# A change to a kernel

A Trainium2 kernel in raw Bass. Each change is traced through the code before it is run; then its result is given, and at the end why.

## The inputs

From the reference program:

~~~python
kernel_name = 'mk_seq_postln_d1_jaxref_r4_79ec0b'
_drawn_inputs = setup_inputs
def setup_inputs(seed: int=0):
    np.random.seed(seed)
    _w = jnp.asarray
    def _L0_attn_setup():
        import jax, jax.numpy as jnp
        import numpy as np
        H = 16
        DK = 128
        DV = 128
        M = 64
        EPS = 1e-05
        CLAMP = 32.0
        ROPE_BASE = 10000.0
        def _rope(x, cos, sin):
            x1, x2 = jnp.split(x, 2, axis=-1)
            return jnp.concatenate([x1 * cos - x2 * sin, x2 * cos + x1 * sin], axis=-1)
        key = jax.random.key(seed)
        ks = jax.random.split(key, 9)
        B, T, D = (1, 512, 512)
        sc = 0.02
        return {'hidden_states': jax.random.normal(ks[0], (B, T, D), jnp.float32), 'Wq': jax.random.normal(ks[1], (H * DK, D), jnp.float32) * sc, 'Wk': jax.random.normal(ks[2], (H * DK, D), jnp.float32) * sc, 'Wv': jax.random.normal(ks[3], (H * DV, D), jnp.float32) * sc, 'Wg': jax.random.normal(ks[4], (H * DV, D), jnp.float32) * sc, 'Wo': jax.random.normal(ks[5], (D, H * DV), jnp.float32) * sc, 'Ws1': jax.random.normal(ks[6], (16, D), jnp.float32) * sc, 'Ws2': jax.random.normal(ks[7], (H * M, 16), jnp.float32) * sc, 'bs2': jnp.zeros((H * M,), jnp.float32), 'g_norm_weight': jnp.ones((DV,), jnp.float32)}
    _L0_attn_in = _L0_attn_setup()
    def _L0_ffn_setup():
        import jax, jax.numpy as jnp
        import numpy as np
        key = jax.random.key(seed)
        k1, k2, k3, k4 = jax.random.split(key, 4)
        B, S, D_IN, D_OUT = (4, 1024, 512, 512)
        x = jax.random.normal(k1, (B, S, D_IN), dtype=jnp.float32)
        weight = jax.random.normal(k2, (D_OUT, D_IN), dtype=jnp.float32) * 0.02
        scale_weight = jax.random.uniform(k3, (D_OUT,), dtype=jnp.float32, minval=0.5, maxval=1.5)
        bias = jax.random.normal(k4, (D_OUT,), dtype=jnp.float32) * 0.02
        return {'x': x, 'weight': weight, 'scale_weight': scale_weight, 'bias': bias}
    _L0_ffn_in = _L0_ffn_setup()
    _d = {'L0_attn_hidden_states': _L0_attn_in['hidden_states'], 'L0_attn_Wq': _L0_attn_in['Wq'], 'L0_attn_Wk': _L0_attn_in['Wk'], 'L0_attn_Wv': _L0_attn_in['Wv'], 'L0_attn_Wg': _L0_attn_in['Wg'], 'L0_attn_Wo': _L0_attn_in['Wo'], 'L0_attn_Ws1': _L0_attn_in['Ws1'], 'L0_attn_Ws2': _L0_attn_in['Ws2'], 'L0_attn_bs2': _L0_attn_in['bs2'], 'L0_attn_g_norm_weight': _L0_attn_in['g_norm_weight'], 'L0_ffn_weight': _L0_ffn_in['weight'], 'L0_ffn_scale_weight': _L0_ffn_in['scale_weight'], 'L0_ffn_bias': _L0_ffn_in['bias']}
    _x0 = _d['L0_attn_hidden_states']
    _d['L0_attn_hidden_states'] = jax.random.normal(jax.random.fold_in(jax.random.key(seed), 1), (4, 512, 512), dtype=_x0.dtype)
    del _x0
    return _d
def setup_inputs(seed=0):
    import zlib
    import numpy as np
    out = dict(_drawn_inputs(seed))
    spreads = {'L0_attn_bs2': (0.0, 0.8), 'L0_attn_g_norm_weight': (1.0, 0.2)}
    factors = {'L0_attn_Wq': 8.0,
     'L0_attn_Wk': 8.0,
     'L0_attn_Ws1': 8.0,
     'L0_attn_Ws2': 8.0,
     'L0_ffn_bias': 3.39}
    for name, (base, spread) in spreads.items():
        noise = np.random.default_rng([zlib.crc32(name.encode()), seed]).standard_normal(out[name].shape)
        drawn = base * np.exp(spread * noise) if base else spread * noise
        out[name] = jnp.asarray(drawn.astype(out[name].dtype))
    for name, factor in factors.items():
        out[name] = (out[name] * factor).astype(out[name].dtype)
    return out
~~~

## The kernel

This version passes the check below. Parts that the changes do not touch are left out, as marked.

~~~python
from contextlib import ExitStack
import concourse.bass as bass
from concourse import mybir
P = 128
BATCH, T, D = 4, 512, 512
HEADS, DK, DV, M = 16, 128, 128, 64
RANK = 16
HG = 4
GROUPS = HEADS // HG
CB = T // P
CHUNKS = BATCH * CB
STEPS = GROUPS * CHUNKS
KT = D // P
F = HG * DK
H = HG * M
CLAMP, EPS = 32.0, 1e-5
SCALE = DK ** -0.5
WQ, WK, WV, WG, WO = range(5)
F32 = mybir.dt.float32
F32R = mybir.dt.float32r
ALU = mybir.AluOpType
ACT = mybir.ActivationFunctionType
AX = mybir.AxisListType
SMALL = {}
# ... lines 25 to 28 left out
SMALL_COLS = SMALL["ws2"][1]
TABLE_COLS = SMALL["ws2"][0]
def gated_slot_attention_block(nc, hs_cols, hs_rows, w_groups, ws1, small_in, ffn_w, ffn_scale, ffn_bias, out):
    with ExitStack() as ctx:
        def sb(name, cols, dt=F32):
            return ctx.enter_context(nc.sbuf_tensor(name, [P, cols], dt))
        def bank(name):
            return ctx.enter_context(nc.psum_tensor(name, [P, 512], F32))
        def sem(name):
            return ctx.enter_context(nc.semaphore(name))
        x_dram = nc.dram_tensor("x_scratch", (1 + CHUNKS + STEPS, P, D), F32, kind="Internal").ap()
        s_dram = nc.dram_tensor("s_scratch", (P, H), F32, kind="Internal").ap()
        o_dram, k_dram = [nc.dram_tensor(n, (P, F), F32, kind="Internal").ap() for n in ("o_scratch", "k_scratch")]
# ... lines 42 to 46 left out
        wf_hi, wf_lo = w_hi[WQ], w_lo[WQ]
# ... lines 48 to 57 left out
        u_rounded, u_scaled = sb("u_rounded", 2 * P, F32R), sb("u_scaled", 2 * P)
        u_all = sb("u_all", CHUNKS * P, F32R)
        masked, w2_and_sq = [sb(n, F)[:, :] for n in ("masked", "w2_and_sq")]
        gate = [sb(f"gate{s}", F)[:, :] for s in range(2)]
# ... lines 62 to 86 left out
        bank_wo = ctx.enter_context(nc.psum_tensor("bank_wo", [P, 1024], F32))
# ... lines 88 to 91 left out
        def w2_of(h):
            start = 512 * (h % 2) + P * (h // 2)
            return bank_wo[:, start:start + P]
        def o_of(h):
            start = 512 * (h % 2) + H + P * (h // 2)
            return bank_wo[:, start:start + P]
        def okT_of(h):
            rows, at = slice(64 * (h % 2), 64 * (h % 2) + 64), H + P * (h // 2)
            return bank_wo[rows, at:at + P]
        def paired(bank_half):
            return bank_wo[:, :].rearrange("p (e k r x) -> p e k r x", e=2, k=2, x=P)[:, :, bank_half, :, :]
        def by_parity(ap):
            return ap.rearrange("p (r e x) -> p e r x", e=2, x=P)
        LAST = 4
        bias_row = rope_b
        def quarters(t):
            return [t[:, D * s:D * s + D] for s in range(LAST)]
        x_row, x1, x1T_hi, x1T_lo = [quarters(t) for t in (w_raw[1], w_raw[0], w_hi[2], w_lo[2])]
        x1_bias, y_row, z = [[t[:, :] for t in four] for four in (
            (qT[0][:, 0:D], kv[0][:, 0:D], kv[1][:, 0:D], qT[0][:, D:2 * D]), (kT[0][:, 0:D], kv[0][:, D:2 * D], kv[1][:, D:2 * D], w2_and_sq), (gate[0], gate[1], masked, rope_a))]
        banks_T, banks_ffn = (bank_c, bank_e, bank_a, bank_s), (bank_qv, bank_kg, bank_t, bank_o)
        def bank_g(n):
            return bank_qv if n == 2 else bank_kg
        FIRST, SECOND = 0, 1
        STATS, MEAN_VAR, VAR_EPS, NEG_MEAN, RSTD, SHIFT, ROWS = range(7)
        norms = []
        for name in ("first", "second"):
            four = [sb(f"{name}_norm{s}", 12) for s in range(LAST)]
            norms.append([[t[:, a:z] for t in four] for a, z in ((0, 6), (6, 8), (8, 9), (9, 10), (10, 11), (11, 12))])
        const_in, ws1_in, ws2_in, scale_in = sem("const_in"), sem("ws1_in"), sem("ws2_in"), sem("scale_in")
        part_in = [sem(f"part_in{s}") for s in range(2)]
        first_in = [[sem(f"first_in{m}_{k}") for k in range(KT)] for m in range(4)]
        first_hs_in = sem("first_hs_in")
        first_hi_made, first_lo_made = sem("first_hi_made"), sem("first_lo_made")
        stored = [sem(f"stored{s}") for s in range(2)]
        hs_in = [sem(f"hs_in{s}") for s in range(2)]
        w_in = [sem(f"w_in{s}") for s in range(2)]
        halves_set, ones_set, ws2_made = sem("halves_set"), sem("ones_set"), sem("ws2_made")
        u_mm, u_hi_made, u_made = sem("u_mm"), sem("u_hi_made"), sem("u_made")
        ws1_hi_made, ws1_lo_made = sem("ws1_hi_made"), sem("ws1_lo_made")
        hs_hi_made, hs_lo_made = sem("hs_hi_made"), sem("hs_lo_made")
        w_hi_made, wq_lo_made, wk_lo_made, wv_lo_made, wg_lo_made, wo_hi_made, wo_lo_made = [
            sem(n) for n in ("w_hi_made", "wq_lo_made", "wk_lo_made", "wv_lo_made", "wg_lo_made", "wo_hi_made",
                             "wo_lo_made")]
        q_mm, k_mm, v_mm, g_mm, s_mm, out_mm = [sem(n) for n in ("q_mm", "k_mm", "v_mm", "g_mm", "s_mm", "out_mm")]
        a_mm, okT_mm, w2_mm, o_mm, states_mm, sT_mm = [
            sem(n) for n in ("a_mm", "okT_mm", "w2_mm", "o_mm", "states_mm", "sT_mm")]
        enzT_made = sem("enzT_made")
        s_blocks_made, s_blocks_out, s1_in = [sem(n) for n in ("s_blocks_made", "s_blocks_out", "s1_in")]
        pT_mm, ok_mm, oT_mm, s1_mm = [sem(n) for n in ("pT_mm", "ok_mm", "oT_mm", "s1_mm")]
        s1_made, k_states_made = sem("s1_made"), sem("k_states_made")
# ... lines 143 to 155 left out
        bias_in, wf_scaled_made, wf_hi_made, wf_lo_made = [
            sem(n) for n in ("bias_in", "wf_scaled_made", "wf_hi_made", "wf_lo_made")]
        x_in = [sem(f"x_in{s}") for s in range(LAST)]
        z_out = [sem(f"z_out{s}") for s in range(LAST)]
        norm_sems = [[sem(f"{name}_{what}_made") for what in
                      ("stats", "mean_var", "var_eps", "neg_mean", "rstd", "shift", "rows")]
                     for name in ("first", "second")]
        biased_made, x1T_mm, x1T_hi_made, x1T_lo_made, ffn_mm, y_made = [
            sem(n) for n in ("biased_made", "x1T_mm", "x1T_hi_made", "x1T_lo_made", "ffn_mm", "y_made")]
        LOOP_STORES = [STEPS // 2, STEPS // 2]
        def parts_of(j):
            return (j + 1) // 2
        def has_state(c):
            return c < CB - 1
        def blocks(ap):
            return ap.rearrange("p (h b x) -> p h b x", h=HG, x=32)
        def blocks_first(ap):
            return ap.rearrange("p (b h x) -> p h b x", h=HG, x=32)
        def of_chunk(pair, j):
            buffer, e = pair_of(j)
            return pair[buffer][:, :].rearrange("p (h e t) -> p h e t", h=HG, e=2)[:, :, e, :]
        def both_of(slot, h):
            return kv[slot].rearrange("p (e a h x) -> p h e a x", e=2, a=4, x=32)[:, h, :, :, :]
        def v_of(slot, h):
            return both_of(slot, h)[:, 1, :, :]
        def done(u, c, ahead=0):
            return u * CB + (c + 1 + ahead)
        def carried(u, c):
            return u * (CB - 1) + (c + 1)
        def all_steps_in_line(body):
            for u in range(GROUPS * BATCH):
                g, b = divmod(u, BATCH)
                last = b == BATCH - 1
                changes = last and g < GROUPS - 1
                for c in range(CB):
                    body(u, g, b, c, changes, CB if changes or not last else CB - 1 - c)
        SLOT = {WQ: 1, WK: 0, WV: 1, WG: 0, WO: 0}
        def wo_in(g):
            return g * 3 + 1
        def s1_on_pe(i):
            return i == 1 or i + 1 == STEPS
        def k_after_p(b, c, last):
            return c == 1 and (last or b == 0)
        def state_no(n):
            return (n - 1) // CB * (CB - 1) + (n - 1) % CB + 1
        def next_raw_in(m, g):
            return g * 3 + (2 if m == WK else 3) if m in (WK, WG) else g * 2 + (1 if m == WQ else 2)
# ... lines 203 to 208 left out
        def first_cols(k):
            return slice(F * k, F * k + F)
        FFN_RAW_IN = 2 * GROUPS - 1
        def pair_of(j):
            return (j - 1) // 2 % 2, (j - 1) % 2
        def in_pair(pair, j):
            buffer, e = pair_of(j)
            return pair[buffer][:, :].rearrange("p (k e t) -> p k e t", e=2, t=P)[:, :, e, :]
        def esT_of(n, r):
            buffer, e = pair_of(n)
            at = 2 * P * r + P * e
            return esT[buffer][:, at:at + P]
        def tiles_of(ap):
            return ap.rearrange("p (k t) -> p k t", t=P)
        def ws1_of(which):
            return ws1_split[:, :].rearrange("p (k e x) -> p k e x", e=2, x=64)[:, :, which, :]
        def ws1_tiles():
            return ws1_raw[:, :].rearrange("p (k x) -> p k x", x=64)
        def has_low_rank(i):
            return i % 2 == 1 and i + 3 <= CHUNKS
        def hs_loaded(j):
            return 16 * ((j - 1) // 2 + (1 if j % 2 == 0 else 0))
        def half_of(n):
            return (n - 1) // 2, (n - 1) % 2
        def per_block(ap):
            return ap.rearrange("p (h a x) -> p h a x", h=HG, x=32)
        def turned_blocks(ap):
            return ap.rearrange("p (a h x) -> p h a x", h=HG, x=32)
        def per_head(ap, n=HG):
            return ap.rearrange("p (h x) -> p h x", h=n)
        def over_heads(ap, n=HG):
            return ap.unsqueeze(1).broadcast_to([P, n, ap.shape[1]])
        def over_columns(ap, n):
            return ap.unsqueeze(2).broadcast_to([P, ap.shape[1], n])
        def last_phase(eng, lag_max, tick, begin=LAST, before=LAST, after={}):
            for t in range(begin, before):
                tick(t, t % LAST)
                if t in after:
                    after[t]()
            with eng.Fori(before // LAST, CHUNKS // LAST) as r:
                for s in range(LAST):
                    tick(r * LAST + s, s)
            for t in range(CHUNKS, CHUNKS + lag_max):
                tick(t, t % LAST)
        def staged(t, s, lag):
            return t - lag, (s - lag) % LAST, not isinstance(t, int) or 0 <= t - lag < CHUNKS
        def state_of(t, which):
            return t[:, :].rearrange("p (r e x) -> p r e x", e=2, x=P)[:, :, which, :]
        block = ctx.enter_context(nc.Block())
        @block.sync
        def _(sp):
            def load_hs(slot, chunk):
                sp.dma_start(hs_raw[slot][:, :], hs_cols[chunk]).then_inc(hs_in[slot], 16)
            def load_x(slot, row):
                sp.dma_start(part[slot][:, :], row).then_inc(part_in[slot], 16)
            def load_w(m, g):
                sp.dma_start(w_raw[SLOT[m]][:, :], w_groups[g, m]).then_inc(w_in[SLOT[m]], 16)
            def load_first(m, k):
                sp.dma_start(first_raw[m][k], w_groups[0, m][:, first_cols(k)]).then_inc(first_in[m][k], 16)
# ... lines 268 to 290 left out
            def load_row(j, s):
                sp.dma_start(x_row[s], x_dram[j + (1 + STEPS)]).then_inc(x_in[s], 16)
            def row_free(j):
                sp.wait_ge(norm_sems[FIRST][ROWS], j + (1 - LAST))
            def store_part(j):
                sp.wait_ge(part_made, j)
                sp.dma_start(x_dram[j + CHUNKS], part[j % 2][:, :]).then_inc(stored[j % 2], 16)
            def by_block(dram, a):
                return dram.rearrange("(b r) (a x) -> a r b x", r=32, x=P)[a]
            def rows_of_block(t, a):
                return t[32 * a:32 * a + 32, :].rearrange("r (b x) -> r b x", x=P)
            def store_o(j):
                sp.wait_ge(o_blocks_made, j)
                for a in range(4):
                    sp.dma_start(by_block(o_dram, a), rows_of_block(o_blocks, a)).then_inc(o_blocks_out, 16)
            def load_o(j):
                sp.wait_ge(o_blocks_out, 64 * j)
                sp.dma_start(oT_raw, o_dram).then_inc(oT_in, 16)
            def store_k(n):
                sp.wait_ge(k_blocks_made, n)
                if n > 1:
                    sp.wait_ge(k_in, 16 * (n - 1))
                for a in range(4):
                    sp.dma_start(by_block(k_dram, a), rows_of_block(k_blocks, a)).then_inc(k_blocks_out, 16)
            def load_k(n, slot):
                sp.wait_ge(k_blocks_out, 64 * n)
                sp.dma_start(kv[slot][:, 0:F], k_dram).then_inc(k_in, 16)
            def store_s(n):
                sp.wait_ge(s_blocks_made, n)
                if n > 1:
                    sp.wait_ge(s1_in, 32 * (n - 1))
                for s in range(4):
                    sp.dma_start(s_dram.rearrange("(b r) (s y) -> s r b y", r=32, s=4)[s],
                                 masked[32 * s:32 * s + 32, 0:H].rearrange("r (b y) -> r b y", b=4)
                                 ).then_inc(s_blocks_out, 16)
            def load_s(n):
                sp.wait_ge(s_blocks_out, 64 * n)
                for h in range(2):
                    sp.dma_start(s1[:, P * h:P * h + P].rearrange("p (s x) -> p s x", x=32),
                                 s_dram.rearrange("p (s h x) -> p h s x", h=2, x=32)[:, h]).then_inc(s1_in, 16)
            def step(u, g, b, c, last, left):
# ... lines 332 to 335 left out
                if left == 1:
                    sp.wait_ge(wf_hi_made, 1)
                    sp.wait_ge(wf_lo_made, 1)
                    for j in range(LAST):
                        load_row(j, j)
                if not left:
# ... lines 342 to 344 left out
                if i + 4 <= STEPS:
                    sp.wait_ge(hs_hi_made, i + 2)
                    sp.wait_ge(hs_lo_made, i + 2)
                    load_hs(c % 2, (i + 3) % CHUNKS)
                if c == 0 and last:
                    load_w(WQ, g + 1)
# ... lines 351 to 366 left out
                if i > 2:
                    sp.wait_ge(stored[i % 2], parts_of(i - 2) * 16)
                load_x(i % 2, hs_rows[i - 1] if i <= CHUNKS else x_dram[i])
                if c == 3 and last:
                    sp.wait_ge(wg_lo_made, g + 1)
# ... lines 372 to 374 left out
                    store_s(carried(u, c) - 1)
                if k_last:
                    load_s(carried(u, c) - 1)
                if left and c != CB - 2:
                    store_k(state_no(i + 1))
                if s_here and not k_last:
                    load_s(carried(u, c) - 1)
                if left and c != CB - 2:
                    load_k(state_no(i + 1), (c + 1) % 2)
            all_steps_in_line(step)
            for j in range(LAST, 2 * LAST):
                row_free(j)
                load_row(j, j % LAST)
            store_part(STEPS - 1)
            store_part(STEPS)
            for s in range(2):
                sp.wait_ge(stored[s], 16 * LOOP_STORES[s])
            with sp.Fori(2, CHUNKS // LAST) as r:
                for s in range(LAST):
                    row_free(r * LAST + s)
                    load_row(r * LAST + s, s)
            for s in range(LAST):
                sp.wait_ge(z_out[s], 16 * CHUNKS // LAST)
        @block.gpsimd
        def _(pool):
            pool.memset(minus_half[:, :], -0.5).then_inc(halves_set, 1)
            pool.memset(ones[:, :], 1.0).then_inc(ones_set, 1)
            def hs_split(j):
                raw = hs_first if j == 1 else hs_raw[(j - 1) % 2]
                pool.wait_ge(hs_hi_made, j)
                pool.tensor_tensor(in_pair(hs_lo, j), tiles_of(raw[:, :]),
                                   in_pair(hs_hi, j).bitcast(F32), ALU.subtract).then_inc(hs_lo_made, 1)
            def q_sum(n, parts=ropes):
                pair, half = half_of(n)
                pool.wait_ge(q_turned, n)
                pool.tensor_tensor(qT[pair % 2][:, F * half:F * half + F], parts[0], parts[1], ALU.add
                                   ).then_inc(q_summed, 1)
            def k_sum(n, parts=ropes):
                pair, half = half_of(n)
                pool.wait_ge(k_turned, n)
                pool.tensor_tensor(kT[pair % 2][:, F * half:F * half + F], parts[0], parts[1], ALU.add
                                   ).then_inc(k_summed, 1)
            def low_part(m, n, made, sums):
                pool.wait_ge(cumsT_made, 2 * sums)
                pool.wait_ge(w_hi_made, n)
                for k in range(KT):
                    cols = slice(F * k, F * k + F)
                    piece = pool.tensor_tensor(w_lo[m][:, cols], w_raw[SLOT[m]][:, cols], w_hi[m][:, cols].bitcast(F32),
                                               ALU.subtract)
                piece.then_inc(made, 1)
            def scale_ffn(sums):
                pool.wait_ge(cumsT_made, 2 * sums)
                pool.wait_ge(w_in[1], 16 * FFN_RAW_IN)
                pool.wait_ge(scale_in, 16)
                for k in range(KT):
                    cols = slice(D * k, D * k + D)
                    pool.tensor_tensor(w_raw[1][:, cols], w_raw[1][:, cols], scale_row[:, :], ALU.mult
                                       ).then_inc(wf_scaled_made, 1)
            def split_ffn(sums):
                pool.wait_ge(cumsT_made, 2 * sums)
                pool.wait_ge(wf_hi_made, 1)
                for k in range(KT):
                    cols = slice(D * k, D * k + D)
                    piece = pool.tensor_tensor(wf_lo[:, cols], w_raw[1][:, cols], wf_hi[:, cols].bitcast(F32), ALU.subtract)
                piece.then_inc(wf_lo_made, 1)
            hs_split(1)
# ... lines 441 to 448 left out
            def tick(t, s):
                j, slot, there = staged(t, s, 2)
                if there:
                    pool.wait_ge(norm_sems[FIRST][ROWS], j + 1)
                    pool.tensor_tensor(x1_bias[slot], x1[slot], bias_row[:, :], ALU.add).then_inc(biased_made, 1)
                for which, lag in ((FIRST, 0), (SECOND, 4)):
                    j, slot, there = staged(t, s, lag)
                    if there:
                        var_eps, rstd = norms[which][VAR_EPS][slot], norms[which][RSTD][slot]
                        pool.wait_ge(norm_sems[which][VAR_EPS], j + 1)
                        pool.tensor_tensor(rstd[:, :], var_eps[:, :], minus_half[:, 0:1], ALU.pow
                                           ).then_inc(norm_sems[which][RSTD], 1)
            def o_norm(j):
                pool.wait_ge(o_gated_made, j)
                pool.wait_ge(var_made, j)
                pool.tensor_tensor(rms[:, :], var[:, :], minus_half[:, :], ALU.pow).then_inc(rms_made, 1)
                pool.wait_ge(rms_made, j)
                pool.tensor_tensor(per_head(o_gated[:, :]), per_head(o_gated[:, :]), over_columns(rms[:, :], DV),
                                   ALU.mult).then_inc(o_norm_made, 1)
            def step(u, g, b, c, last, left):
                if done(u, c) > 1:
# ... lines 470 to 499 left out
        def _(act):
            def copy(dst, src, scale=1.0):
                return act.activation(dst, src, ACT.Copy, scale=scale)
            def u_hi(n, chunks=1):
                act.wait_ge(u_mm, n)
                if n > chunks:
                    act.wait_ge(u_made, n - chunks)
                cols = slice(0, P * chunks)
                act.activation(u_rounded[:, cols], u_acc[:, cols], ACT.Identity, bias=one_row
                               ).then_inc(u_hi_made, chunks)
                copy(u_scaled[:, cols], u_acc[:, cols], u_of_own).then_inc(u_hi_made, chunks)
            def ws2_hi(a, b):
                copy(ws2_low[:, a:b], ws2_raw[:, a:b]).then_inc(ws2_made, 1)
                copy(ws2_raw[:, a:b], ws2_raw[:, a:b], w_of_own).then_inc(ws2_made, 1)
            def first_hi(m):
                for k in range(KT):
                    act.wait_ge(first_in[m][k], 16)
                    copy(w_hi[m][:, first_cols(k)], first_raw[m][k]).then_inc(first_hi_made, 1)
            def w_split(m, loads):
                act.wait_ge(w_in[SLOT[m]], 16 * loads)
                copy(w_hi[m][:, :], w_raw[SLOT[m]][:, :]).then_inc(w_hi_made, 1)
            def first_hs_split():
                act.wait_ge(first_hs_in, 16)
                copy(in_pair(hs_hi, 1), tiles_of(hs_first[:, :])).then_inc(hs_hi_made, 1)
            def hs_split(j):
                act.wait_ge(hs_in[(j - 1) % 2], hs_loaded(j))
                copy(in_pair(hs_hi, j), tiles_of(hs_raw[(j - 1) % 2][:, :])).then_inc(hs_hi_made, 1)
            def exp_s(slot, n):
                act.wait_ge(s_clipped, n)
                act.activation(es[slot][:, :], s_clip[:, :], ACT.Exp).then_inc(es_made, 1)
            def exp_sT(pair):
                turned = esT[pair % 2][:, :]
                act.wait_ge(sT_clipped, pair + 1)
                act.activation(turned, turned, ACT.Exp).then_inc(esT_made, 1)
            def all_v(slot):
                return kv[slot].rearrange("p (e a h x) -> p e h a x", e=2, a=4, x=32)[:, 1, :, :, :]
            def from_bank(dst, src, wait, n, made):
                act.wait_ge(wait, n)
                copy(dst, src).then_inc(made, 1)
# ... lines 539 to 560 left out
            from_bank(all_v(1), per_block(bank_c[:, :]), v_mm, 2, v_made)
            ws2_hi(H, GROUPS * H)
            def rows(which, j, slot, src, dst):
                neg_mean, rstd, shift = [norms[which][k][slot] for k in (NEG_MEAN, RSTD, SHIFT)]
                act.wait_ge(norm_sems[which][RSTD], j + 1)
                act.activation(shift[:, :], neg_mean[:, :], ACT.Copy, scale=rstd[:, 0:1]
                               ).then_inc(norm_sems[which][SHIFT], 1)
                act.wait_ge(norm_sems[which][SHIFT], j + 1)
                act.activation(dst, src, ACT.Identity, bias=shift[:, 0:1], scale=rstd[:, 0:1]
                               ).then_inc(norm_sems[which][ROWS], 1)
            def turned_x1(j, slot):
                act.wait_ge(x1T_mm, j + 1)
                copy(x1T_hi[slot], banks_T[slot][:, :]).then_inc(x1T_hi_made, 1)
            def tick(t, s, turn=True):
                j, slot, there = staged(t, s, 1)
                if there and turn:
                    turned_x1(j, slot)
                j, slot, there = staged(t, s, 0)
                if there:
                    rows(FIRST, j, slot, x_row[slot], x1[slot])
                j, slot, there = staged(t, s, 4)
                if there:
                    if not isinstance(j, int) or j >= LAST:
                        act.wait_ge(z_out[slot], (j - slot) * (16 // LAST))
                    rows(SECOND, j, slot, y_row[slot], z[slot])
                    act.wait_ge(norm_sems[SECOND][ROWS], j + 1)
                    act.dma_start(out[j], z[slot]).then_inc(z_out[slot], 16)
            def step(u, g, b, c, last, left):
                i, n = done(u, c), done(u, c, 1)
                if c % 2 and i + 4 <= STEPS:
                    hs_split(i + 3)
                if not left:
                    turned_x1(0, 0)
                if has_low_rank(i):
                    u_hi(i + 3, 2)
                if c == 1 and b == 0:
                    if g:
                        act.wait_ge(out_mm, i - 2)
                    act.wait_ge(w_in[0], wo_in(g) * 16)
                    copy(wo_hi[:, :], w_raw[0][:, :], gn).then_inc(wo_hi_made, 1)
                if last and c == 1:
                    act.wait_ge(q_mm, i + 2)
                    w_split(WQ, next_raw_in(WQ, g))
                if left == CB - 2:
                    act.wait_ge(wf_scaled_made, KT)
                    act.wait_ge(q_mm, STEPS)
                    copy(wf_hi[:, :], w_raw[1][:, :]).then_inc(wf_hi_made, 1)
                if last and c == 1:
                    act.wait_ge(k_mm, i + 2)
                    w_split(WK, next_raw_in(WK, g))
                def k_states():
                    from_bank(state_of(states, 0), state_of(bank_c, 0), states_mm, carried(u, c), k_states_made)
# ... lines 613 to 618 left out
                def round_oT():
                    if i == 2:
                        act.wait_ge(ws2_made, 6)
                    if i > 2:
                        act.wait_ge(out_mm, i - 2)
                    if i > 1:
                        from_bank(per_block(oT_hi), turned_blocks(oT_raw), oT_in, 16 * (i - 1), oT_hi_made)
# ... lines 626 to 646 left out
                if has_state(c):
                    if i == 1:
                        k_states()
                    if s1_on_pe(i):
                        from_bank(s1[:, :], s1_acc, s1_mm, 1 if i == 1 else 2, s1_made)
                    act.wait_ge(w2_mm, i)
                    copy(state_of(states, 1), state_of(bank_c, 1)).then_inc(states_made, 1)
# ... lines 654 to 668 left out
        def _(dve):
            def minus_hi(dst, src, hi):
                return dve.tensor_tensor(dst, src, hi.bitcast(F32), ALU.subtract)
            def u_lo(n, chunks=1):
                dve.wait_ge(u_hi_made, 2 * n)
                cols = slice(0, P * chunks)
                dve.scalar_tensor_tensor(u_all[:, P * (n - chunks):P * n], u_rounded[:, cols].bitcast(F32), u_of_hi,
                                         u_scaled[:, cols], ALU.mult, ALU.add).then_inc(u_made, chunks)
            def ws2_lo(a, b, n):
                dve.wait_ge(ws2_made, n)
                dve.scalar_tensor_tensor(ws2_part[:, a:b], ws2_low[:, a:b].bitcast(F32), w_of_hi,
                                         ws2_raw[:, a:b], ALU.mult, ALU.add).then_inc(ws2_made, 1)
            def first_lo(m, begin=0, end=KT):
                for k in range(begin, end):
                    dve.wait_ge(first_hi_made, KT * m + k + 1)
                    minus_hi(w_lo[m][:, first_cols(k)], first_raw[m][k], w_hi[m][:, first_cols(k)]
                             ).then_inc(first_lo_made, 1)
            def rotate(n, bank_in, turned, parts):
                pair, _ = half_of(n)
                at = slice(2 * P * (pair % 2), 2 * P * (pair % 2) + 2 * P)
                two_heads = "p (h t) -> p h t"
                dve.tensor_tensor(parts[0].rearrange(two_heads, h=2), bank_in[:, :].rearrange(two_heads, h=2),
                                  over_heads(cos_t[:, at], 2), ALU.mult)
                for to, off in ((slice(0, 64), slice(64, P)), (slice(64, P), slice(0, 64))):
                    last = dve.tensor_tensor(parts[1][to, :].rearrange(two_heads, h=2),
                                             bank_in[off, :].rearrange(two_heads, h=2),
                                             sin_t[to, at].unsqueeze(1).broadcast_to([64, 2, 2 * P]), ALU.mult)
                last.then_inc(turned, 1)
            def rotate_q(n, bank_in, summed, before, parts=ropes):
                dve.wait_ge(q_mm, n)
                if before:
                    dve.wait_ge(summed, before)
                rotate(n, bank_in, q_turned, parts)
            def rotate_k(n, bank_in, summed, before, parts=ropes):
                dve.wait_ge(k_mm, n)
                dve.wait_ge(summed, before)
                rotate(n, bank_in, k_turned, parts)
            def low_half(m, n, made, half):
                dve.wait_ge(w_hi_made, n)
                cols = slice(KT * F // 2 * half, KT * F // 2 * (half + 1))
                part_made = minus_hi(w_lo[m][:, cols], w_raw[SLOT[m]][:, cols], w_hi[m][:, cols])
                if half:
                    part_made.then_inc(made, 1)
            def wo_low_half(g, half):
                dve.wait_ge(wo_hi_made, g + 1)
                cols = slice(HG * D // 2 * half, HG * D // 2 * (half + 1))
                dve.scalar_tensor_tensor(wo_lo[:, cols], w_raw[0][:, cols], gn, wo_hi[:, cols].bitcast(F32),
                                         ALU.mult, ALU.subtract).then_inc(wo_lo_made, 1)
            def lo(dst, src, hi, hi_made, n, made):
                dve.wait_ge(hi_made, n)
                minus_hi(dst, src, hi).then_inc(made, 1)
            def clip(n):
                dve.wait_ge(s_mm, n)
                dve.tensor_scalar(s_clip[:, :], slots_acc, CLAMP, -CLAMP, ALU.min, ALU.max).then_inc(s_clipped, 1)
            def clip_turned(pair):
                dve.wait_ge(sT_mm, pair + 1)
                dve.tensor_scalar(esT[pair % 2][:, :], bank_e[:, :], CLAMP, -CLAMP, ALU.min, ALU.max
                                  ).then_inc(sT_clipped, 1)
            def make_gate(slot, n):
                dve.wait_ge(th_made, n)
                dve.scalar_tensor_tensor(gate[slot][:, :], gate[slot][:, :], 1.0, bank_g(n)[:, :], ALU.add, ALU.mult
                                         ).then_inc(gate_made, 1)
            def sum_es(slot, n, first):
                dve.wait_ge(esT_made, (n - 1) // 2 + 1)
                if first and n == 1:
                    dve.wait_ge(ones_set, 1)
                for r in range(2):
                    initial = 0.0 if first else cumsT[1 - slot][:, P * r + P - 1:P * r + P]
                    cols = slice(P * r, P * r + P)
                    dve.tensor_tensor_scan(cumsT[slot][:, cols], ones[:, :], esT_of(n, r), initial, ALU.mult, ALU.add
                                           ).then_inc(cumsT_made, 1)
            def invert_sums(slot, n):
                dve.wait_ge(cumsT_made, 2 * n)
                dve.reciprocal(enzT[:, :], cumsT[slot][:, :]).then_inc(enzT_made, 1)
            def mask_a(n):
                dve.wait_ge(a_mm, n)
                dve.tensor_tensor(per_head(masked[:, :]), per_head(bank_a[:, :]), over_heads(keep), ALU.mult
                                  ).then_inc(a_masked, 1)
            def add_part(j, bank_out):
                dve.wait_ge(out_mm, j)
                dve.wait_ge(part_in[j % 2], parts_of(j) * 16)
                dve.tensor_tensor(part[j % 2][:, :], bank_out[:, :], part[j % 2][:, :], ALU.add
                                  ).then_inc(part_made, 1)
            def turn_k_blocks(j, n):
                dve.wait_ge(k_summed, 2 * ((j - 1) // 2) + 2)
                if n > 1:
                    dve.wait_ge(k_blocks_out, 64 * (n - 1))
                dve.transpose(blocks_first(k_blocks[:, :]),
                              of_chunk(kT, j).rearrange("p h (b x) -> p h b x", x=32)).then_inc(k_blocks_made, 1)
            def turn_s_blocks(n):
                dve.wait_ge(k_states_made, n + 1)
                if n > 1:
                    dve.wait_ge(s_blocks_out, 64 * (n - 1))
                dve.transpose(masked[:, 0:H].rearrange("p (b h x) -> p h b x", b=4, x=32),
                              state_of(states, 0).rearrange("p h (b x) -> p h b x", x=32)).then_inc(s_blocks_made, 1)
            def turn_blocks(j):
                dve.wait_ge(o_norm_made, j)
                if j == 1:
                    dve.wait_ge(ws2_made, 6)
                if j > 1:
                    dve.wait_ge(o_blocks_out, 64 * (j - 1))
                dve.transpose(blocks_first(o_blocks), blocks(o_gated[:, :])).then_inc(o_blocks_made, 1)
            def mask_w2(n):
                dve.wait_ge(w2_mm, n)
                dve.tensor_tensor(by_parity(w2_and_sq), paired(0),
                                  keep.unsqueeze(1).unsqueeze(1).broadcast_to([P, 2, 2, P]), ALU.mult
                                  ).then_inc(w2_masked, 1)
            first_lo(WQ)
# ... lines 777 to 788 left out
            dve.wait_ge(ws1_hi_made, 1)
            minus_hi(ws1_of(1), ws1_tiles(), ws1_of(0)).then_inc(ws1_lo_made, 1)
            sum_es(0, 1, True)
            make_gate(0, 1)
            invert_sums(0, 1)
            mask_a(1)
            turn_k_blocks(1, 1)
            first_lo(WG)
            def stats(which, slot, row):
                dve.bn_stats(norms[which][STATS][slot][:, :], row).then_inc(norm_sems[which][STATS], 1)
            def mean_var(which, slot):
                dve.bn_aggr(norms[which][MEAN_VAR][slot][:, :], norms[which][STATS][slot][:, :]
                            ).then_inc(norm_sems[which][MEAN_VAR], 1)
            def norm_factors(which, j, slot):
                moments, var_eps, neg_mean = [norms[which][k][slot] for k in (MEAN_VAR, VAR_EPS, NEG_MEAN)]
                dve.wait_ge(norm_sems[which][MEAN_VAR], j + 1)
                dve.tensor_scalar(neg_mean[:, :], moments[:, 0:1], -1.0, None, ALU.mult)
                dve.tensor_scalar(var_eps[:, :], moments[:, 1:2], EPS, None, ALU.add
                                  ).then_inc(norm_sems[which][VAR_EPS], 1)
            def x1T_split(j, slot):
                lo(x1T_lo[slot], banks_T[slot][:, :], x1T_hi[slot], x1T_hi_made, j + 1, x1T_lo_made)
            def tick(t, s, split=True):
                first, second, middle = [staged(t, s, lag) for lag in (0, 4, 2)]
                if first[2]:
                    j, slot, _ = first
                    dve.wait_ge(x_in[slot], (j - slot) * (16 // LAST) + 16)
                    stats(FIRST, slot, x_row[slot])
                if second[2]:
                    j, slot, _ = second
                    dve.wait_ge(ffn_mm, j + 1)
                    dve.wait_ge(biased_made, j + 1)
                    dve.tensor_tensor(y_row[slot], banks_ffn[slot][:, :], x1_bias[slot], ALU.add).then_inc(y_made, 1)
                    dve.wait_ge(y_made, j + 1)
                    stats(SECOND, slot, y_row[slot])
                if first[2]:
                    dve.wait_ge(norm_sems[FIRST][STATS], first[0] + 1)
                if second[2]:
                    dve.wait_ge(norm_sems[SECOND][STATS], second[0] + 1)
                if middle[2] and split:
                    j, slot, _ = middle
                    x1T_split(j, slot)
                for which, (j, slot, there) in ((FIRST, first), (SECOND, second)):
                    if there:
                        mean_var(which, slot)
                for which, (j, slot, there) in ((FIRST, first), (SECOND, second)):
                    if there:
                        norm_factors(which, j, slot)
            def step(u, g, b, c, last, left):
# ... lines 837 to 845 left out
                dve.wait_ge(okT_mm, i)
                dve.scalar_tensor_tensor(okT, okT_acc, SCALE, enzT[:, :], ALU.mult, ALU.mult).then_inc(ok_scaled, 1)
                if not left:
                    add_part(i - 2, bank_t)
# ... lines 850 to 863 left out
                dve.wait_ge(ok_maxed, i)
                dve.tensor_tensor(per_head(prob), per_head(ok_acc), over_columns(ok_max[:, :], M), ALU.subtract
                                  ).then_inc(ok_shifted, 1)
                if i == 1:
# ... lines 868 to 875 left out
                def sum_p():
                    dve.wait_ge(prob_made, i)
                    dve.tensor_reduce(p_sum[:, :], per_head(prob), AX.X, ALU.add).then_inc(prob_summed, 1)
                    dve.wait_ge(prob_summed, i)
                    dve.scalar_tensor_tensor(eps_sum[:, :], p_sum[:, :], 4 * EPS, p_sum[:, :], ALU.mult, ALU.mult
                                             ).then_inc(eps_scaled, 1)
                if left:
# ... lines 883 to 893 left out
                def lo_oT():
                    lo(per_block(oT_lo), turned_blocks(oT_raw), per_block(oT_hi), oT_hi_made, i - 1, oT_lo_made)
                dve.wait_ge(pT_mm, i)
                dve.tensor_tensor(pT[:, :], bank_t[:, 0:H], enzT[:, :], ALU.mult).then_inc(pT_made, 1)
                if not left:
                    sum_p()
# ... lines 900 to 923 left out
                dve.tensor_tensor(by_parity(o_gated[:, :]), paired(1), by_parity(gate[c % 2]), ALU.mult
                                  ).then_inc(o_gated_made, 1)
                dve.tensor_reduce(sum_sq[:, :], per_head(w2_and_sq[:, :]), AX.X, ALU.add).then_inc(sq_summed, 1)
                dve.wait_ge(sq_summed, i)
                dve.wait_ge(eps_scaled, i)
# ... lines 929 to 939 left out
            def last_oT():
                lo(last_oT_lo, bank_o[:, :], last_oT_hi, oT_hi_made, STEPS, oT_lo_made)
# ... lines 942 to 948 left out
        def _(pe):
            def product(dst, lhs, rhs, start=True, stop=True, **kw):
                for n, (x, y) in enumerate(((lhs[0], rhs[0]), (lhs[0], rhs[1]), (lhs[1], rhs[0]))):
                    mm = pe.matmul(dst, x, y, start=start and n == 0, stop=stop and n == 2, **kw)
                return mm
            def cols(pair, a, n):
                return tuple(t[:, a:a + n] for t in pair)
            def chunk_tile(j, k):
                buffer, e = pair_of(j)
                return cols((hs_hi[buffer], hs_lo[buffer]), 2 * P * k + P * e, P)
            def project_turned(m, n, dst, first_lows=None):
                pair, half = half_of(n)
                for k in range(KT):
# ... lines 962 to 973 left out
            def project(m, dst, j):
                for k in range(KT):
                    mm = product(dst[:, :], chunk_tile(j, k),
                                 cols((w_hi[m], w_lo[m]), F * k, F), start=k == 0, stop=k == KT - 1)
                return mm
            def turned_logits(n, g):
                pair, _ = half_of(n)
                if pair:
                    pe.wait_ge(sT_clipped, pair)
                at = P * ((n - 1) % CHUNKS)
                for r in range(2):
                    mm = pe.matmul(bank_e[:, 2 * P * r:2 * P * r + 2 * P], ws2_part[:, g * H + P * r:g * H + P * r + P],
                                   u_all[:, at:at + 2 * P], start=True, stop=True)
                mm.then_inc(sT_mm, 1)
            def s2_of(h):
                at = 2 * P * (h // 2) + P
                return states[64 * (h % 2):64 * (h % 2) + 64, at:at + P]
            def head_of(pair, j, h):
                buffer, e = pair_of(j)
                return pair[buffer][:, 2 * P * h + P * e:2 * P * h + P * e + P]
            def scores(n):
                pe.wait_ge(k_summed, 2 * ((n - 1) // 2) + 2)
                pe.wait_ge(q_summed, 2 * ((n - 1) // 2) + 2)
                for h in range(HG):
                    mm = pe.matmul(bank_a[:, P * h:P * h + P], head_of(kT, n, h), head_of(qT, n, h),
                                   start=True, stop=True)
                mm.then_inc(a_mm, 1)
            def low_rank_pair(n):
                pair, _ = half_of(n)
                for k in range(KT):
                    hi, lo = cols((hs_hi[pair % 2], hs_lo[pair % 2]), 2 * P * k, 2 * P)
                    pe.matmul(u_acc, ws1_split[:, P * k:P * k + P], hi, start=k == 0, stop=False,
                              skip_group_check=True)
                    mm = pe.matmul(u_acc[0:64, :], ws1_split[:, P * k:P * k + 64], lo, start=False,
                                   stop=k == KT - 1, skip_group_check=True)
                mm.then_inc(u_mm, 2)
            def low_rank(hs, e):
                for k in range(KT):
                    mm = pe.matmul(u_acc[64 * (k % 2):64 * (k % 2) + 64, P * e:P * e + P], ws1_raw[:, 64 * k:64 * k + 64],
                                   hs[:, P * k:P * k + P], start=k < 2 and e == 0, stop=k >= 2, skip_group_check=True)
                mm.then_inc(u_mm, 1)
            def first_project(m, dst):
                for k in range(KT):
                    pe.wait_ge(first_in[m][k], 16)
                    mm = pe.matmul(dst[:, :], hs_first[:, P * k:P * k + P], first_raw[m][k], start=k == 0,
                                   stop=k == KT - 1)
                return mm
# ... lines 1021 to 1041 left out
            low_rank(hs_raw[1], 1)
            pe.wait_ge(hs_hi_made, 2)
            pe.wait_ge(hs_lo_made, 2)
            project_turned(WK, 1, bank_kg, KT * WK).then_inc(k_mm, 1)
            project_turned(WK, 2, bank_c).then_inc(k_mm, 1)
            pe.wait_ge(const_in, 16)
            pe.wait_ge(q_turned, 1)
            first_project(WV, bank_qv).then_inc(v_mm, 1)
            pe.wait_ge(ws2_made, 3)
            pe.wait_ge(u_made, 1)
            pe.matmul(slots_acc, u_all[:, 0:P], ws2_part[:, 0:H], start=True, stop=True).then_inc(s_mm, 1)
            turned_logits(1, 0)
            pe.wait_ge(k_turned, 1)
            first_project(WG, bank_kg).then_inc(g_mm, 1)
            pe.wait_ge(q_turned, 2)
            scores(1)
            pe.wait_ge(k_turned, 2)
            pe.wait_ge(first_lo_made, KT * WV + KT)
            project(WV, bank_c, 2).then_inc(v_mm, 1)
            def ffn(j, slot):
                pe.wait_ge(x1T_lo_made, j + 1)
                for k in range(KT):
                    mm = product(banks_ffn[slot][:, :], cols((x1T_hi[slot], x1T_lo[slot]), P * k, P),
                                 cols((wf_hi, wf_lo), D * k, D), start=k == 0, stop=k == KT - 1)
                mm.then_inc(ffn_mm, 1)
            def turn_x1(j, slot):
                pe.wait_ge(norm_sems[FIRST][ROWS], j + 1)
                for k in range(KT):
                    mm = pe.transpose(banks_T[slot][:, P * k:P * k + P], x1[slot][:, P * k:P * k + P], ident)
                mm.then_inc(x1T_mm, 1)
            def tick(t, s):
                j, slot, there = staged(t, s, 2)
                if there:
                    ffn(j, slot)
                j, slot, there = staged(t, s, 0)
                if there:
                    turn_x1(j, slot)
            def step(u, g, b, c, last, left):
                i, n = done(u, c), done(u, c, 1)
                now, nxt = c % 2, (c + 1) % 2
                def project_out(j):
                    if c == 1 and b == 0:
                        pe.wait_ge(wo_hi_made, g + 1)
                        pe.wait_ge(wo_lo_made, g * 2 + 2)
                    pe.wait_ge(oT_lo_made, j)
                    for h in range(HG):
                        mm = product(bank_t[:, :], cols((oT_hi, oT_lo), P * h, P), cols((wo_hi, wo_lo), D * h, D),
                                     start=h == 0, stop=h == HG - 1)
                    mm.then_inc(out_mm, 1)
# ... lines 1091 to 1116 left out
                if c:
                    pe.wait_ge(states_made, carried(u, c - 1))
                    if s1_on_pe(i - 1):
                        pe.wait_ge(s1_made, 1 if i == 2 else 2)
                    else:
                        pe.wait_ge(s1_in, 32 * (carried(u, c - 1) - 1))
                for h in range(HG):
# ... lines 1124 to 1131 left out
                def add_states():
                    pe.wait_ge(es_made, i)
                    pe.wait_ge(k_in, 16 * carried(u, c))
                    if i == 1:
                        pe.wait_ge(v_made, 2)
                    for h in range(HG):
                        acc = bank_c[64 * (h % 2):64 * (h % 2) + 64, 2 * P * (h // 2):2 * P * (h // 2) + 2 * P]
                        mm = pe.matmul(acc.rearrange("m (e a x) -> m e a x", e=2, x=32),
                                       es[now][:, M * h:M * h + M], both_of(now, h),
                                       start=c == 0 and h < 2, stop=True, skip_group_check=True)
                    mm.then_inc(states_mm, 1)
# ... lines 1143 to 1249 left out
            def last_out(j, dst, split):
                pe.wait_ge(oT_lo_made, j)
                for h in range(HG):
                    mm = product(dst[:, :], cols(split, P * h, P), cols((wo_hi, wo_lo), D * h, D),
                                 start=h == 0, stop=h == HG - 1)
                mm.then_inc(out_mm, 1)
# ... lines 1256 to 1262 left out
def kernel(**inputs):
# ... lines 1264 to 1266 left out
    def arr(name):
        return np.ascontiguousarray(inputs[name])
    hs = arr("L0_attn_hidden_states").reshape(CHUNKS, P, D)
    hs_cols = hs.reshape(CHUNKS, P, KT, P).transpose(0, 3, 2, 1).reshape(CHUNKS, P, KT * P)
    def grouped(w):
        return w.reshape(GROUPS, F, KT, P).transpose(0, 3, 2, 1).reshape(GROUPS, P, KT * F)
# ... lines 1273 to 1316 left out
    args = [nc.dram_tensor(n, a.shape, mybir.dt.from_np(a.dtype), kind="ExternalInput").ap() for n, a in arrays.items()]
    out = nc.dram_tensor("out", (CHUNKS, P, D), F32, kind="ExternalOutput").ap()
# ... lines 1319 to 1322 left out
~~~

## The check

Each version is built for the chip and then run in the instruction-level simulator with its race detector on. The run must end, and the outputs must be finite and agree with the reference within bounds. A version can fail by a data race, a semaphore race, a deadlock, NaN or inf, wrong values, a read of memory that it has not written, or a refusal by the build. The simulator fills memory that was never written with NaN and refuses most reads of bytes that still belong to an earlier tile.

## Change 1, to the kernel above

~~~diff
--- before.py
+++ after.py
@@ -118,6 +118,11 @@
         for name in ("first", "second"):
             four = [sb(f"{name}_norm{s}", 12) for s in range(LAST)]
             norms.append([[t[:, a:z] for t in four] for a, z in ((0, 6), (6, 8), (8, 9), (9, 10), (10, 11), (11, 12))])
+        last_stats = sb("last_stats", 12)
+        def is_last_row(j):
+            return isinstance(j, int) and j == CHUNKS - 1
+        def row_half(t, e):
+            return t[:, D // 2 * e:D // 2 * e + D // 2]
         const_in, ws1_in, ws2_in, scale_in = sem("const_in"), sem("ws1_in"), sem("ws2_in"), sem("scale_in")
         part_in = [sem(f"part_in{s}") for s in range(2)]
         first_in = [[sem(f"first_in{m}_{k}") for k in range(KT)] for m in range(4)]
@@ -393,8 +398,10 @@
                 for s in range(LAST):
                     row_free(r * LAST + s)
                     load_row(r * LAST + s, s)
+            sp.wait_ge(norm_sems[SECOND][ROWS], CHUNKS + 1)
+            sp.dma_start(row_half(out[CHUNKS - 1], 1), row_half(z[LAST - 1], 1)).then_inc(z_out[LAST - 1], 16)
             for s in range(LAST):
-                sp.wait_ge(z_out[s], 16 * CHUNKS // LAST)
+                sp.wait_ge(z_out[s], 16 * CHUNKS // LAST + (16 if s == LAST - 1 else 0))
         @block.gpsimd
         def _(pool):
             pool.memset(minus_half[:, :], -0.5).then_inc(halves_set, 1)
@@ -579,7 +586,10 @@
                 if there:
                     rows(FIRST, j, slot, x_row[slot], x1[slot])
                 j, slot, there = staged(t, s, 4)
-                if there:
+                if there and is_last_row(j):
+                    act.wait_ge(norm_sems[SECOND][ROWS], j + 1)
+                    act.dma_start(row_half(out[j], 0), row_half(z[slot], 0)).then_inc(z_out[slot], 16)
+                elif there:
                     if not isinstance(j, int) or j >= LAST:
                         act.wait_ge(z_out[slot], (j - slot) * (16 // LAST))
                     rows(SECOND, j, slot, y_row[slot], z[slot])
@@ -807,8 +817,31 @@
                                   ).then_inc(norm_sems[which][VAR_EPS], 1)
             def x1T_split(j, slot):
                 lo(x1T_lo[slot], banks_T[slot][:, :], x1T_hi[slot], x1T_hi_made, j + 1, x1T_lo_made)
+            def last_row(j, slot):
+                moments, rstd = norms[SECOND][MEAN_VAR][slot], norms[SECOND][RSTD][slot]
+                dve.wait_ge(biased_made, j + 1)
+                for e in range(2):
+                    dve.wait_ge(ffn_mm, j + 1 + e)
+                    dve.tensor_tensor(row_half(y_row[slot], e), row_half(banks_ffn[slot], e), row_half(x1_bias[slot], e),
+                                      ALU.add).then_inc(y_made, 1)
+                    dve.wait_ge(y_made, j + 1 + e)
+                    dve.bn_stats(last_stats[:, 6 * e:6 * e + 6], row_half(y_row[slot], e)
+                                 ).then_inc(norm_sems[SECOND][STATS], 1)
+                dve.wait_ge(norm_sems[SECOND][STATS], j + 2)
+                dve.bn_aggr(moments[:, :], last_stats[:, :]).then_inc(norm_sems[SECOND][MEAN_VAR], 1)
+                dve.wait_ge(norm_sems[SECOND][MEAN_VAR], j + 1)
+                dve.tensor_scalar(norms[SECOND][VAR_EPS][slot][:, :], moments[:, 1:2], EPS, None, ALU.add
+                                  ).then_inc(norm_sems[SECOND][VAR_EPS], 1)
+                dve.wait_ge(norm_sems[SECOND][RSTD], j + 1)
+                dve.wait_ge(z_out[slot], (j - slot) * (16 // LAST))
+                for e in range(2):
+                    dve.tensor_scalar(row_half(z[slot], e), row_half(y_row[slot], e), moments[:, 0:1], rstd[:, 0:1],
+                                      ALU.subtract, ALU.mult).then_inc(norm_sems[SECOND][ROWS], 1)
             def tick(t, s, split=True):
                 first, second, middle = [staged(t, s, lag) for lag in (0, 4, 2)]
+                if second[2] and is_last_row(second[0]):
+                    last_row(second[0], second[1])
+                    return
                 if first[2]:
                     j, slot, _ = first
                     dve.wait_ge(x_in[slot], (j - slot) * (16 // LAST) + 16)
@@ -1060,6 +1093,14 @@
             project(WV, bank_c, 2).then_inc(v_mm, 1)
             def ffn(j, slot):
                 pe.wait_ge(x1T_lo_made, j + 1)
+                if is_last_row(j):
+                    for e in range(2):
+                        for k in range(KT):
+                            mm = product(row_half(banks_ffn[slot], e), cols((x1T_hi[slot], x1T_lo[slot]), P * k, P),
+                                         cols((wf_hi, wf_lo), D * k + D // 2 * e, D // 2), start=k == 0,
+                                         stop=k == KT - 1)
+                        mm.then_inc(ffn_mm, 1)
+                    return
                 for k in range(KT):
                     mm = product(banks_ffn[slot][:, :], cols((x1T_hi[slot], x1T_lo[slot]), P * k, P),
                                  cols((wf_hi, wf_lo), D * k, D), start=k == 0, stop=k == KT - 1)
~~~

### Trace

1. Hunks in the diff's order.
- Allocation: `last_stats`, 12 fp32 columns (48 bytes per partition), plus `is_last_row` and `row_half` (256 columns each).
- `sync`: waits for `norm_sems[SECOND][ROWS]` at `CHUNKS + 1` = 17, stores the right half of `z[3]`, and waits for `z_out[3]` at 80.
- `act` tick: row 15 no longer calls `rows(SECOND, ...)`. It waits for ROWS at 16 and stores the left half.
- `dve`: `last_row` computes y, statistics and z in halves. It touches `y_row[3]`, `banks_ffn[3]` = `bank_o`, `x1_bias[3]`, `moments`, VAR_EPS, RSTD and `z[3]`. `tick` returns early.
- `pe`: `ffn` for row 15 runs as two 256-column groups in `bank_o`, with one `ffn_mm` increment each.

2. Which ticks take the new branch? In the `Fori`, `t` is not an int, so `is_last_row` is false. The tail runs `t` = 16 to 19 where the lag is 4. At `t` = 19, `j` = 15 and slot = (3 - 4) % 4 = 3. On PE the lag is 2, so `t` = 17 gives `j` = 15 and slot 3. A middle trip such as row 9 keeps the old path. At `t` = 19 on DVE, `first` has j = 19 and `middle` has j = 17, neither present, so the early return drops no work.

3. Do the `ffn_mm` counts fit? Rows 0 to 14 give 15, the left half 16, the right half 17. DVE waits for `j + 1 + e`, which is 16 and then 17. Only PE increments this semaphore, in program order, and the Trainium skill (TensorE) states that matmuls complete in order. `y_made` likewise reaches 16 and 17. STATS reaches 17 against `j + 2` = 17, MEAN_VAR 16 and VAR_EPS 16. Pool then raises RSTD to 16. No cycle appears: Pool's row 15 needs VAR_EPS only, and DVE needs RSTD afterwards.

4. Are the values right? Each half contracts all four K tiles, with `wf` columns `D * k + 256 * e`. The second `start` clears bits over the bank but no data, and the first group is already complete, so its sums stay. `bn_aggr` receives two equal 6-column records. `(y - mean) * rstd` equals the old ACT form, and both pointer scalars are fp32. NEG_MEAN and SHIFT are no longer read for row 15. Finite, correct arithmetic results if the ordering holds.

5. Does anything still use `z[3]` or `y_row[3]`? Row 11 stored `z[3]`, the third of rows 3, 7 and 11. `dve.wait_ge(z_out[slot], (j - slot) * (16 // LAST))` is 12 * 4 = 48, exactly three stores. That store follows ACT's wait for row 11's ROWS, so ACT had also finished reading `y_row[3]`. ACT's chain of row 15 work then leads to `ffn_mm` 16, which covers the earlier write of y as well. Both row 15 halves add 16, so 80 is the full total and names no partial completion.

6. What happens in `bank_o` between the halves? DVE waits for `ffn_mm` 16 and reads columns 0 to 255. PE meanwhile issues twelve matmuls into columns 256 to 511, with no wait for `y_made`. The bytes are disjoint, but bank and quadrants are the same. The Trainium skill's PSUM page states that such an overlap raises PSUM_COLLISION even at disjoint columns. This is a genuine bank conflict on the chip. Whether the detector reports disjoint columns cannot be read from these lines. The passing code fills `u_acc` in 128-column parts with `low_rank(..., e)`, and `u_hi` reads them, but the lines ordering those accesses are partly left out.

7. Who increments `norm_sems[SECOND][ROWS]`? Rows 0 to 14 come from ACT, through the final activation in `rows`. Row 15 now comes twice from DVE. Is DVE's increment ordered after ACT's row 14 increment?
- ACT at `t` = 18 waits for RSTD 15, makes SHIFT, issues the `z[2]` activation, and then waits for ROWS at 15 before storing row 14.
- DVE at `t` = 19 waits for `biased_made` 16, `ffn_mm` 16 and 17, its own counts, RSTD 16 and `z_out[3]` 48.
- `biased_made` and RSTD are Pool's, and Pool's SECOND path waits only for VAR_EPS. `ffn_mm` follows FIRST rows and the turned copies, which ACT issued by tick 16. `z_out[3]` at 48 reaches back to row 11.
- None of these depends on ACT's row 14 activation, SHIFT or ROWS.

8. Values: after row 13, ROWS is 14. If ACT is late on row 14, DVE's left-half increment makes it 15. Then `act.wait_ge(norm_sems[SECOND][ROWS], j + 1)` with j = 14 passes while the activation into `z[2]` may be unfinished, and `act.dma_start(out[j], z[slot])` can read stale rows. ACT issue order does not order a DMA after a datapath write. So the wait for 15 can be met by increments from two engines that nothing orders. Before the change, every increment came from ACT in row order.

9. The other ROWS waits: ACT's 16 needs at least one DVE increment, since ACT contributes at most 15, so the left half is written. `sync`'s 17 needs all increments, so the right half is written. The ambiguity belongs to row 14's wait, and it exists whether or not the usual timing makes ACT finish first.

10. Remaining places: `last_stats` is written in both 6-column halves before `bn_aggr`, and STATS 17 closes that read. Its 48 bytes are small. `row_half(out[15], e)` covers disjoint columns, so the two stores do not overlap.

11. Forecast: two ordering faults remain. The half-bank overlap in `bank_o` comes earlier, but it is counted only if the detector works by bank. The shared ROWS semaphore has increments from ACT and DVE without an order, and row 14's wait for 15 can be met by either. The semaphore race ranks first because the printed lines settle it fully, with the bank conflict as the main alternative.

Verdict before the run: it fails with a semaphore race (chance of passing: 13 in 100).

### Result

The version failed with a data race.

~~~text
PsumBankConflict: PSUM bank conflict (core 0): DVE READ(bank_wo) and the earlier PE WRITE(bank_wo) both use PSUM bank 7, partitions 0-31, and nothing orders them: the earlier instruction is PE instruction #7676 and engine DVE is only synchronized with PE instructions through #7664.
Prior Instruction I-17213 :  PE Matmult out=[dt.float32@bank_wo_set+768:[[1024, 128], [1, 256]]] in=[dt.float32r@w_hi0_set+1792:[[2048, 128], [1, 256]], dt.float32r@w_lo2_set+1920:[[2048, 128], [1, 128]]] start_tensor_calc=False stop_tensor_calc=True tile_size=(128, 128) tile_position=(0, 0)  update:S[ffn_mm]++1
Current Instruction I-8077 : DVE TensorTensor wait:S[ffn_mm]>=16 out=[dt.float32@w2_and_sq_set:[[512, 128], [1, 256]]] in=[dt.float32@bank_wo_set+512:[[1024, 128], [1, 256]], dt.float32@qT0_set+512:[[1024, 128], [1, 256]]] op=AluOpType.add  update:S[y_made]++1
~~~

## Trying a fix

Step 6 found this fault: the `y_made` add reads `bank_wo` from 512 after `ffn_mm` 16, while PE #7676 writes +768 in bank 7 beyond DVE's synchronization at #7664. The right half needs its own bank; step 7's shared ROWS count also needs ordering.

~~~diff
--- before.py
+++ after.py
@@ -823,6 +823,6 @@
                 for e in range(2):
                     dve.wait_ge(ffn_mm, j + 1 + e)
-                    dve.tensor_tensor(row_half(y_row[slot], e), row_half(banks_ffn[slot], e), row_half(x1_bias[slot], e),
-                                      ALU.add).then_inc(y_made, 1)
+                    dve.tensor_tensor(row_half(y_row[slot], e), row_half(banks_ffn[(slot + e) % LAST], e),
+                                      row_half(x1_bias[slot], e), ALU.add).then_inc(y_made, 1)
                     dve.wait_ge(y_made, j + 1 + e)
                     dve.bn_stats(last_stats[:, 6 * e:6 * e + 6], row_half(y_row[slot], e)
@@ -835,4 +835,5 @@
                 dve.wait_ge(norm_sems[SECOND][RSTD], j + 1)
                 dve.wait_ge(z_out[slot], (j - slot) * (16 // LAST))
+                dve.wait_ge(norm_sems[SECOND][ROWS], j)
                 for e in range(2):
                     dve.tensor_scalar(row_half(z[slot], e), row_half(y_row[slot], e), moments[:, 0:1], rstd[:, 0:1],
@@ -1097,5 +1098,6 @@
                     for e in range(2):
                         for k in range(KT):
-                            mm = product(row_half(banks_ffn[slot], e), cols((x1T_hi[slot], x1T_lo[slot]), P * k, P),
+                            mm = product(row_half(banks_ffn[(slot + e) % LAST], e),
+                                         cols((x1T_hi[slot], x1T_lo[slot]), P * k, P),
                                          cols((wf_hi, wf_lo), D * k + D // 2 * e, D // 2), start=k == 0,
                                          stop=k == KT - 1)
~~~

The right half moves to `bank_qv`, whose last reader, row 12's add, precedes the `x1T_lo_made` 16 that PE awaits. DVE can then read the left bank during the second group. Waiting for ROWS 15 puts both DVE increments after ACT's row 14, which needs nothing from DVE's row 15, so no cycle appears. No count or space total changes. The two-record `bn_aggr` and the split stores, first exercised now, are the remaining risk. Chance of passing: 88 in 100.

The patched version passed the check.

The run confirms that the reported conflict is gone and that `bn_aggr` and the split stores pass; the patched version was not run on a chip. The patch cures the fault and keeps all of the split. It gives up the chance for DVE's row 15 `tensor_scalar` halves to run before ACT finishes row 14. The added ROWS wait mends step 7's race in the code, but no run tested that hunk alone. No further place to mend shows. The lines that declare `bank_qv` are left out, so that it is a bank of its own rests on the run and not on printed code.

## Why change 1 failed

The deciding rule, on the Trainium skill's PSUM page, keeps engines apart by bank and quadrant, not by address. Before the change each row had one group and one `ffn_mm` increment, raised by its last matmul, and the add waited for it. PE next wrote the same bank four rows later, behind `x1T_lo_made`, which DVE raised after that add.

A chip would be harmed too: the page reports an error status and mostly wrong data for colliding reads, disjoint columns included.

The trace in hindsight. Step 6 described the reported conflict, twelve matmuls included, then left open "Whether the detector reports disjoint columns". Step 11 ranked it second on that doubt. The check's list of outcomes does not name a PSUM bank conflict, but the run reports one as a data race, and the PSUM page says disjoint columns collide, so nothing printed supported the discount. The order in `last_row` also decides: the add out of `banks_ffn` comes before the `tensor_scalar` that increments `norm_sems[SECOND][ROWS]`, so the bank conflict is met first.

The second fault, steps 7 and 8, follows from the code, but the failing run stopped before it and does not show it. The patched version keeps the shared count and has DVE wait for ROWS at 15 before its first increment, so row 14's wait cannot be met by DVE in place of ACT. Step 9 is too narrow where it says that the ambiguity belongs to row 14's wait. DVE's row 15 work needs nothing from ACT after `turned_x1` of row 15, which ACT does in tick 16 before its second-norm work on row 12. ACT's waits for ROWS at 13 and 14, for rows 12 and 13, were therefore exposed in the same way, and DVE's wait for 15 covers them too.

To carry over. When one PSUM result is split into halves so that a reader can start on the first, check that the second half's matmuls go to another bank or to other quadrants, or wait for that read; disjoint columns of one bank in the same quadrants are not enough.
